# A change to a kernel

A Trainium2 kernel in Tile. Each change is traced through the code before it is run; then its result is given, and at the end why.

## The inputs

From the reference program:

~~~python
kernel_name = 'mk_prb_d2_jaxref_r4_6b225a'
~~~

The reference program's inputs, by name, type and shape:

~~~text
L0_attn_x: float32 [2, 2048, 256]
L0_attn_c_attn_w: float32 [256, 768]
L0_attn_c_attn_b: float32 [768]
L0_attn_c_proj_w: float32 [256, 256]
L0_attn_c_proj_b: float32 [256]
L0_ffn_ln_g: float32 [256]
L0_ffn_ln_b: float32 [256]
L0_ffn_abel_w: float32 [256, 256]
L0_ffn_abel_b: float32 [256]
L0_ffn_gate_w_moe: float32 [256, 8]
L0_ffn_gate_b_moe: float32 [8]
L0_ffn_w1: float32 [8, 256, 1024]
L0_ffn_b1: float32 [8, 1024]
L0_ffn_w2: float32 [8, 1024, 256]
L0_ffn_b2: float32 [8, 256]
L0_ffn_gens: float32 [3, 256, 256]
L0_ffn_mix_w: float32 [512, 1]
L0_ffn_mix_b: float32 [1]
L1_attn_in_proj_w: float32 [1024, 256]
L1_attn_conv_w: float32 [512, 1, 4]
L1_attn_conv_b: float32 [512]
L1_attn_x_proj_w: float32 [48, 512]
L1_attn_dt_proj_w: float32 [512, 16]
L1_attn_dt_proj_b: float32 [512]
L1_attn_A_log: float32 [512, 16]
L1_attn_D: float32 [512]
L1_attn_out_proj_w: float32 [256, 512]
L1_ffn_weight: float32 [256, 256]
L1_ffn_alpha: float32 [1]
L1_ffn_bias: float32 [256]
~~~

## The kernel

This version passes the check below. Parts that the changes do not touch are left out, as marked.

~~~python
from contextlib import ExitStack
import numpy as np
import concourse.bass as bass
import concourse.tile as tile
from concourse import mybir
from concourse.masks import make_identity
from concourse._compat import with_exitstack
F32 = mybir.dt.float32
AF = mybir.ActivationFunctionType
ALU = mybir.AluOpType
AX = mybir.AxisListType
PSUM = bass.MemoryType.PSUM
DRAM = bass.MemoryType.DRAM
P = 128
B = 2
S = 2048
D = 256
NT = B * S // P
TPB = S // P
CH = 512
H = 16
HS = 16
NG = 4
E = 8
# ... lines 25 to 27 left out
NB = DI // P
# ... lines 29 to 32 left out
BIG = 3.0e38
TERMS = 15
THETA = 2.0
SQUARINGS = 18
# ... lines 37 to 39 left out
def _place(table, sizes):
    at = 0
    for name, n in sizes:
        table[name] = (at, at + n)
        at += n
    return at
NCOLS = _place(
    _COLS,
    [
        ("bq", NG),
        ("bk", NG),
# ... lines 51 to 60 left out
NROWS = _place(
    _ROWS,
    [
        ("bv", D),
# ... lines 65 to 69 left out
        ("bias", D),
        ("abel_b", D),
        ("thr", SQUARINGS),
# ... lines 73 to 76 left out
def tile_model(ctx: ExitStack, tc: tile.TileContext, t, out):
    nc = tc.nc
    const = ctx.enter_context(tc.tile_pool(name="const", bufs=1))
# ... lines 80 to 83 left out
    def col(name):
        a, z = _COLS[name]
        return cols[:, a:z]
    def row(name):
        a, z = _ROWS[name]
        return rows[:, a:z]
    ident = const.tile([P, P], F32, name="ident")
    make_identity(nc, ident)
    ones = const.tile([P, P], F32, name="ones")
    nc.gpsimd.memset(ones, 1.0)
    xa = const.tile([P, NT, D], F32, name="xa")
    rot = const.tile([P, 2, D], F32, name="rot")
    def rstd_of(pool, mv, n, name):
        r = pool.tile([P, n], F32, tag="rstd", name=name)
        nc.vector.tensor_scalar(r, mv[:, :, 1], EPS, None, ALU.add)
        nc.scalar.activation(r, r, AF.Sqrt)
        nc.vector.reciprocal(r, r)
        return r
    def stats_of(pool, src, n, name):
        st = pool.tile([P, n, 6], F32, tag="st", name=f"st_{name}")
        mv = pool.tile([P, n, 2], F32, tag="mv", name=f"mv_{name}")
        for i in range(n):
            nc.vector.bn_stats(st[:, i, :], src[:, i, :])
            nc.vector.bn_aggr(mv[:, i, :], st[:, i, :])
        return mv
    def normalised(pool, src, mv, r, n, tag, name):
        y = pool.tile([P, n, D], F32, tag=tag, name=name)
        for i in range(n):
            nc.vector.tensor_scalar(
                y[:, i, :], src[:, i, :], mv[:, i, 0:1], r[:, i : i + 1], ALU.subtract, ALU.mult
            )
        return y
    x_tiles = t["x"].rearrange("(n p) d -> p n d", p=P)
# ... lines 117 to 124 stand in the diff
                name="pa_ps", bufs=4, space=PSUM
            ) as pa_ps:
                for c in range(NCH):
                    xg = xa[:, c * QT : (c + 1) * QT, :]
                    nc.sync.dma_start(xg, x_tiles[:, c * QT : (c + 1) * QT, :])
                for c in range(NCH):
                    xg = xa[:, c * QT : (c + 1) * QT, :]
                    mv = stats_of(pa, xg, QT, f"a{c}")
                    r = rstd_of(pa, mv, QT, f"ra{c}")
                    n1 = normalised(pa, xg, mv, r, QT, "n1", f"n1_{c}")
                    mv2 = stats_of(pa, n1, QT, f"b{c}")
                    r2 = rstd_of(pa, mv2, QT, f"rb{c}")
                    n2 = normalised(pa, n1, mv2, r2, QT, "n2", f"n2_{c}")
                    for k in range(2):
                        p1 = pa_ps.tile([P, CH], F32, tag="tr", name=f"p1_{c}_{k}")
                        p2 = pa_ps.tile([P, CH], F32, tag="tr", name=f"p2_{c}_{k}")
                        for i in range(QT):
                            ds = slice(k * P, (k + 1) * P)
                            nc.tensor.transpose(p1[:, i * P : (i + 1) * P], n1[:, i, ds], ident)
# ... lines 144 to 163 stand in the diff
    eye = pool.tile([P, 2, D], F32, tag="eye", bufs=1, name="eye")
    nc.gpsimd.memset(eye, 0.0)
    for k in range(2):
        nc.gpsimd.tensor_copy(eye[:, k, k * P : (k + 1) * P], ident)
    def product(lt, r, name):
        ps = ps_pool.tile([P, 2, D], F32, tag="misc", name=name)
        for m in range(2):
            for k in range(2):
                nc.tensor.matmul(
                    ps[:, m, :],
                    lhsT=lt[:, k, m * P : (m + 1) * P],
                    rhs=r[:, k, :],
                    start=(k == 0),
                    stop=(k == 1),
                )
        return ps
    def transposed(r, tag, bufs, name):
        ps = ps_pool.tile([P, 2, D], F32, tag="misc", name=f"{name}_ps")
        for m in range(2):
            for k in range(2):
                nc.tensor.transpose(
                    ps[:, k, m * P : (m + 1) * P], r[:, m, k * P : (k + 1) * P], ident
                )
        rt = pool.tile([P, 2, D], F32, tag=tag, bufs=bufs, name=name)
        nc.scalar.copy(rt, ps)
        return rt
    left = None
    for g in range(3):
        a = pool.tile([P, 2, D], F32, tag="ga", bufs=1, name=f"ga{g}")
        nc.sync.dma_start(a, t["gens"][g])
        at = pool.tile([P, 2, D], F32, tag="gat", bufs=1, name=f"gat{g}")
        nc.sync.dma_start(at, t["gens_t"][g])
        ab = pool.tile([P, 2, D], F32, tag="r", bufs=2, name=f"ab{g}")
        nc.scalar.activation(ab, a, AF.Abs)
        ps = ps_pool.tile([P, 2, D], F32, tag="misc", name=f"nrm{g}")
        for k in range(2):
            nc.tensor.matmul(ps[:, 0, :], lhsT=ones, rhs=ab[:, k, :], start=(k == 0), stop=(k == 1))
        norm = pool.tile([P, 1], F32, tag="norm", bufs=1, name=f"norm{g}")
        nc.vector.tensor_reduce(norm, ps[:, 0, :], AX.X, ALU.max)
        yield
        on = pool.tile([P, SQUARINGS], F32, tag="on", bufs=1, name=f"on{g}")
        nc.vector.tensor_scalar(on, row("thr"), norm, None, ALU.is_lt)
        off = pool.tile([P, SQUARINGS], F32, tag="off", bufs=1, name=f"off{g}")
        nc.vector.tensor_scalar(off, on, -0.5, 1.0, ALU.mult, ALU.add)
        down = pool.tile([P, SQUARINGS], F32, tag="down", bufs=1, name=f"down{g}")
        nc.vector.tensor_tensor_scan(down, off, off, 1.0, ALU.mult, ALU.bypass)
        scale = down[:, SQUARINGS - 1 : SQUARINGS]
        nc.vector.tensor_scalar(off, on, -1.0, 1.0, ALU.mult, ALU.add)
        fine = pool.tile([P, 2], F32, tag="fine", bufs=1, name=f"fine{g}")
        nc.vector.tensor_scalar(fine[:, 0:1], norm, NAN_NORM, None, ALU.is_lt)
        nc.vector.reciprocal(fine[:, 1:2], fine[:, 0:1])
        nc.vector.tensor_tensor(fine[:, 0:1], fine[:, 0:1], fine[:, 1:2], ALU.mult)
        nc.vector.tensor_tensor(on[:, 0:1], on[:, 0:1], fine[:, 0:1], ALU.mult)
        nc.vector.tensor_tensor(off[:, 0:1], off[:, 0:1], fine[:, 0:1], ALU.mult)
        yield
        nc.vector.tensor_scalar(at, at, scale, None, ALU.mult)
        nc.vector.tensor_scalar(a, a, scale, 1.0 / TERMS, ALU.mult, ALU.mult)
        r = pool.tile([P, 2, D], F32, tag="r", bufs=2, name=f"r{g}")
        nc.vector.tensor_tensor(r, a, eye, ALU.add)
        yield
        for k in range(TERMS - 1, 0, -1):
            ps = product(at, r, f"h{g}_{k}")
            r = pool.tile([P, 2, D], F32, tag="r", bufs=2, name=f"r{g}_{k}")
            nc.vector.scalar_tensor_tensor(r, ps, 1.0 / k, eye, ALU.mult, ALU.add)
            yield
        rt = transposed(r, "rt", 1, f"rt{g}")
        yield
        for i in range(SQUARINGS):
            j = SQUARINGS - 1 - i
            ps = product(rt, r, f"q{g}_{i}")
            keep = pool.tile([P, 2, D], F32, tag="ga", bufs=1, name=f"keep{g}_{i}")
            nc.scalar.activation(keep, r, AF.Copy, scale=off[:, j : j + 1])
            r = pool.tile([P, 2, D], F32, tag="r", bufs=2, name=f"r{g}_q{i}")
            nc.vector.scalar_tensor_tensor(r, ps, on[:, j : j + 1], keep, ALU.mult, ALU.add)
            yield
            if i < SQUARINGS - 1:
                rt = transposed(r, "rt", 1, f"rt{g}_{i}")
                yield
        if g == 0:
            left = transposed(r, "left", 1, "left0")
        elif g == 1:
            ps = product(r, left, "left1_ps")
            left = pool.tile([P, 2, D], F32, tag="left", bufs=1, name="left1")
            nc.scalar.copy(left, ps)
        else:
            ps = product(left, r, "rot_ps")
            nc.scalar.copy(rot, ps)
        yield
def attention(tc, t, col, row, ident, ones, xn1T, xa, rot):
# ... lines 253 to 454 stand in the diff
    QT = CH // P
    with ExitStack() as ctx:
        mp = ctx.enter_context(tc.tile_pool(name="mo", bufs=1))
        moeT = mp.tile([P, 2, B * S], F32, name="moeT")
        aw = mp.tile([P, 2, D], F32, name="aw")
        nc.sync.dma_start(aw, t["abel_w"])
        with ExitStack() as c1:
            gp = c1.enter_context(tc.tile_pool(name="mo_g", bufs=1))
            wp = c1.enter_context(tc.tile_pool(name="mo_w", bufs=2))
            hp = c1.enter_context(tc.tile_pool(name="mo_h", bufs=2))
            ps_h = c1.enter_context(tc.tile_pool(name="mo_ph", bufs=3, space=PSUM))
            ps_o = c1.enter_context(tc.tile_pool(name="mo_po", bufs=3, space=PSUM))
            ps_m = c1.enter_context(tc.tile_pool(name="mo_pm", bufs=2, space=PSUM))
            gw = gp.tile([P, 2, E], F32, name="gw")
            nc.sync.dma_start(gw, t["gate_w"])
            b2 = gp.tile([E, D], F32, name="b2")
            nc.sync.dma_start(b2, t["b2"])
            ps = ps_m.tile([P, NT, E], F32, tag="misc", name="lg_ps")
            for n in range(NT):
                for k in range(2):
                    nc.tensor.matmul(
                        ps[:, n, :],
                        lhsT=xn2T[:, k, n * P : (n + 1) * P],
                        rhs=gw[:, k, :],
                        start=(k == 0),
                        stop=(k == 1),
                    )
            full = [P, NT, E]
            lg = gp.tile(full, F32, name="lg")
            nc.vector.tensor_tensor(lg, ps, row("gate_b").unsqueeze(1).to_broadcast(full), ALU.add)
            iota = row("iota").unsqueeze(1).to_broadcast(full)
            late = gp.tile([P, E], F32, name="late")
            nc.vector.tensor_scalar(late, row("iota"), float(E), None, ALU.add)
            late = late.unsqueeze(1).to_broadcast(full)
            tmp = gp.tile(full, F32, name="tmp")
            best, picks = [], []
            for i in range(2):
                m = gp.tile([P, NT], F32, name=f"best{i}")
                nc.vector.tensor_reduce(m, lg, AX.X, ALU.max)
                nc.vector.tensor_tensor(
                    tmp, lg, m.unsqueeze(2).to_broadcast(full), ALU.is_equal
                )
                nc.vector.tensor_scalar(tmp, tmp, -float(E), None, ALU.mult)
                nc.vector.tensor_tensor(tmp, tmp, late, ALU.add)
                at = gp.tile([P, NT], F32, name=f"at{i}")
                nc.vector.tensor_reduce(at, tmp, AX.X, ALU.min)
                pick = gp.tile(full, F32, name=f"pick{i}")
                nc.vector.tensor_tensor(
                    pick, iota, at.unsqueeze(2).to_broadcast(full), ALU.is_equal
                )
                best.append(m)
                picks.append(pick)
                if i == 0:
                    nc.vector.tensor_scalar(tmp, pick, -BIG, None, ALU.mult)
                    nc.vector.tensor_tensor(lg, lg, tmp, ALU.add)
            w2nd = gp.tile([P, NT], F32, name="w2nd")
            nc.vector.tensor_tensor(w2nd, best[1], best[0], ALU.subtract)
            nc.scalar.activation(w2nd, w2nd, AF.Exp)
            w1st = gp.tile([P, NT], F32, name="w1st")
            nc.vector.tensor_scalar(w1st, w2nd, 1.0, None, ALU.add)
            nc.vector.reciprocal(w1st, w1st)
            nc.vector.tensor_tensor(w2nd, w2nd, w1st, ALU.mult)
            for pick, wt in zip(picks, (w1st, w2nd)):
                nc.vector.tensor_tensor(pick, pick, wt.unsqueeze(2).to_broadcast(full), ALU.mult)
            nc.vector.tensor_tensor(lg, picks[0], picks[1], ALU.add)
            wT = gp.tile([E, B * S], F32, name="wT")
            for c in range(NCH):
                ps = ps_m.tile([E, CH], F32, tag="misc", name=f"wT_{c}")
                for i in range(QT):
                    nc.tensor.transpose(ps[:, i * P : (i + 1) * P], lg[:, c * QT + i, :], ident)
# ... lines 525 to 527 left out
            nc.gpsimd.affine_select(
                out=one,
                in_=one,
                pattern=[[-1, E], [0, P]],
                compare_op=ALU.not_equal,
                fill=1.0,
                base=0,
                channel_multiplier=1,
            )
            for e in range(E):
# ... lines 538 to 541 left out
                for c in range(NCH):
                    cs = slice(c * CH, (c + 1) * CH)
                    hT = hp.tile([P, NF, CH], F32, tag="hT", name=f"hT_{e}_{c}")
                    for f in range(NF):
                        ph = ps_h.tile([P, CH], F32, tag="h", name=f"h_{e}_{c}_{f}")
                        for k in range(2):
                            nc.tensor.matmul(
                                ph,
                                lhsT=w1[:, k, f * P : (f + 1) * P],
                                rhs=xn2T[:, k, cs],
# ... lines 552 to 554 left out
                        nc.scalar.activation(
                            hT[:, f, :], ph, AF.Gelu, bias=col("b1")[:, e * NF + f : e * NF + f + 1]
                        )
                    pw = ps_m.tile([P, CH], F32, tag="misc", name=f"w_{e}_{c}")
                    nc.tensor.matmul(pw, lhsT=one[:, e, :], rhs=wT[:, cs], start=True, stop=True)
                    wb = hp.tile([P, CH], F32, tag="wb", name=f"wb_{e}_{c}")
                    nc.scalar.copy(wb, pw)
                    for d in range(2):
                        po = ps_o.tile([P, CH], F32, tag="o", name=f"o_{e}_{c}_{d}")
                        for f in range(NF):
                            nc.tensor.matmul(
                                po,
# ... lines 567 to 572 left out
                        nc.vector.tensor_tensor(ow, po, wb, ALU.mult)
                        if e == 0:
                            pb = ps_m.tile([P, CH], F32, tag="misc", name=f"b2_{c}_{d}")
                            nc.tensor.matmul(
                                pb, lhsT=b2[:, d * P : (d + 1) * P], rhs=wT[:, cs], start=True, stop=True
                            )
                            nc.vector.tensor_tensor(moeT[:, d, cs], ow, pb, ALU.add)
                        else:
                            nc.vector.tensor_tensor(moeT[:, d, cs], moeT[:, d, cs], ow, ALU.add)
        with ExitStack() as c2:
            fp = c2.enter_context(tc.tile_pool(name="mo_f", bufs=2))
            ps_f = c2.enter_context(tc.tile_pool(name="mo_pf", bufs=6, space=PSUM))
            W = 4
            for n0 in range(0, NT, W):
                both = fp.tile([P, W, 2, D], F32, tag="both", name=f"both_{n0}")
                for c in range(W // 2):
                    pa = ps_f.tile([P, 2, D], F32, tag="f", name=f"pa_{n0}_{c}")
                    pn = ps_f.tile([P, 2, D], F32, tag="f", name=f"pn_{n0}_{c}")
                    for i in range(2):
                        at = (n0 + 2 * c + i) * P
                        for k in range(2):
                            nc.tensor.matmul(
                                pa[:, i, :],
                                lhsT=xn2T[:, k, at : at + P],
# ... lines 597 to 600 left out
                        nc.tensor.matmul(
                            pa[:, i, :], lhsT=ones[0:1, :], rhs=row("abel_b")[0:1, :], start=False, stop=True
                        )
                        for k in range(2):
                            nc.tensor.matmul(
                                pn[:, i, :],
                                lhsT=moeT[:, k, at : at + P],
                                rhs=rot[:, k, :],
# ... lines 609 to 611 left out
                    nc.scalar.activation(both[:, 2 * c : 2 * c + 2, 0, :], pa, AF.Gelu)
                    nc.vector.tensor_copy(both[:, 2 * c : 2 * c + 2, 1, :], pn)
                mixed = fp.tile([P, W, 2 * D], F32, tag="mixed", name=f"mixed_{n0}")
                nc.vector.tensor_tensor(
                    mixed,
                    both.rearrange("p w s d -> p w (s d)"),
                    row("mix_w").unsqueeze(1).to_broadcast([P, W, 2 * D]),
                    ALU.mult,
                )
                g = fp.tile([P, W], F32, tag="g", name=f"g_{n0}")
                nc.vector.tensor_reduce(g, mixed, AX.X, ALU.add)
                nc.scalar.activation(g, g, AF.Sigmoid, bias=row("mix_b"))
                diff = fp.tile([P, W, D], F32, tag="diff", name=f"diff_{n0}")
                nc.gpsimd.tensor_tensor(diff, both[:, :, 1, :], both[:, :, 0, :], ALU.subtract)
                nc.vector.tensor_tensor(diff, diff, g.unsqueeze(2).to_broadcast([P, W, D]), ALU.mult)
                nc.gpsimd.tensor_tensor(diff, diff, both[:, :, 0, :], ALU.add)
                nc.vector.tensor_tensor(xa[:, n0 : n0 + W, :], xa[:, n0 : n0 + W, :], diff, ALU.add)
def state_space(tc, t, col, row, ident, ones, xa, out_tiles, stats_of, rstd_of):
    nc = tc.nc
    NC = S // CH
    QT = CH // P
    NPER = 2
    with ExitStack() as ctx:
        w = ctx.enter_context(tc.tile_pool(name="ss_w", bufs=1))
        one = ctx.enter_context(tc.tile_pool(name="ss_1", bufs=1))
        two = ctx.enter_context(tc.tile_pool(name="ss_2", bufs=2))
        bcp = ctx.enter_context(tc.tile_pool(name="ss_bc", bufs=2))
        wk = ctx.enter_context(tc.tile_pool(name="ss_k", bufs=5))
        dr = ctx.enter_context(tc.tile_pool(name="ss_d", bufs=2, space=DRAM))
        ps_y = ctx.enter_context(tc.tile_pool(name="ss_py", bufs=1, space=PSUM))
        ps_m = ctx.enter_context(tc.tile_pool(name="ss_pm", bufs=4, space=PSUM))
# ... lines 643 to 651 left out
        nc.scalar.activation(a_neg, col("a_log"), AF.Exp)
        nc.vector.tensor_scalar(a_neg, a_neg, -1.0, None, ALU.mult)
        wt = w.tile([P, 2, D], F32, name="wt")
        nc.sync.dma_start(wt, t["weight"])
        tern = w.tile([P, 2, D], F32, name="tern")
        nc.scalar.activation(tern, wt, AF.Abs)
        part = w.tile([P, 1], F32, name="part")
        nc.vector.tensor_reduce(part, tern, AX.XY, ALU.add)
        ps = ps_m.tile([P, 1], F32, tag="mm", name="absum")
        nc.tensor.matmul(ps, lhsT=ones, rhs=part, start=True, stop=True)
        lim = w.tile([P, 2], F32, name="lim")
        nc.vector.tensor_scalar(lim[:, 0:1], ps, 1.0 / (D * D), 0.7, ALU.mult, ALU.mult)
        nc.vector.tensor_scalar(lim[:, 1:2], lim[:, 0:1], -1.0, None, ALU.mult)
        nc.vector.tensor_scalar(tern, wt, lim[:, 0:1], None, ALU.is_gt)
        nc.vector.tensor_scalar(wt, wt, lim[:, 1:2], None, ALU.is_lt)
        nc.vector.tensor_tensor(tern, tern, wt, ALU.subtract)
        nc.vector.tensor_scalar(tern, tern, row("alpha"), None, ALU.mult)
        mvs, rs = [], []
        for c in range(NT // QT):
            mv = w.tile([P, QT, 2], F32, name=f"mv3_{c}")
            st = one.tile([P, QT, 6], F32, tag="st", bufs=2, name=f"st3_{c}")
            xg = xa[:, c * QT : (c + 1) * QT, :]
            for i in range(QT):
                nc.vector.bn_stats(st[:, i, :], xg[:, i, :])
                nc.vector.bn_aggr(mv[:, i, :], st[:, i, :])
            r = w.tile([P, QT], F32, name=f"r3_{c}")
            nc.vector.tensor_scalar(r, mv[:, :, 1], EPS, None, ALU.add)
            nc.scalar.activation(r, r, AF.Sqrt)
            nc.vector.reciprocal(r, r)
            mvs.append(mv)
            rs.append(r)
        carry, tail = [], []
        for b in range(B):
            cr = w.tile([P, DS, NB], F32, name=f"carry{b}")
            nc.gpsimd.memset(cr, 0.0)
            carry.append(cr)
            tl = w.tile([P, NB, DC - 1], F32, name=f"tail{b}")
            nc.gpsimd.memset(tl, 0.0)
            tail.append(tl)
        def work(name):
            return wk.tile([P, NB, CH], F32, tag="wk", name=name)
        for c in range(NC):
            for b in range(B):
                u = f"{b}_{c}"
                g = b * NC + c
                n0 = g * QT
                xg = xa[:, n0 : n0 + QT, :]
                n3 = one.tile([P, QT, D], F32, tag="n3", name=f"n3_{u}")
                for i in range(QT):
                    nc.vector.tensor_scalar(
# ... lines 702 to 706 left out
                        ALU.mult,
                    )
                nc.gpsimd.tensor_tensor(
                    xg, xg, row("bias").unsqueeze(1).to_broadcast([P, QT, D]), ALU.add
                )
                xnT = two.tile([P, 2, CH], F32, tag="xnT", name=f"xnT_{u}")
                for k in range(2):
                    ps = ps_m.tile([P, CH], F32, tag="mm", name=f"tr_{u}_{k}")
                    for i in range(QT):
                        nc.tensor.transpose(
                            ps[:, i * P : (i + 1) * P], n3[:, i, k * P : (k + 1) * P], ident
                        )
                    nc.scalar.copy(xnT[:, k, :], ps)
# ... lines 720 to 722 left out
                for m in range(2 * NB):
                    ps = ps_m.tile([P, CH], F32, tag="mm", name=f"in_{u}_{m}")
# ... lines 725 to 732 left out
                    if m < NB:
                        nc.scalar.copy(xr[:, m, DC - 1 :], ps)
# ... lines 735 to 737 left out
                for m in range(NB):
                    cw = col("conv_w")[:, m * DC : (m + 1) * DC]
                    nc.vector.tensor_scalar(
# ... lines 741 to 743 left out
                        col("conv_b")[:, m : m + 1],
                        ALU.mult,
                        ALU.add,
                    )
                    for k in range(1, DC):
                        nc.vector.scalar_tensor_tensor(
                            cv[:, m, :], xr[:, m, k : k + CH], cw[:, k : k + 1], cv[:, m, :], ALU.mult, ALU.add
# ... lines 751 to 754 left out
                ps = ps_m.tile([DR + 2 * DS, CH], F32, tag="mm", name=f"xp_{u}")
# ... lines 756 to 764 left out
                for m in range(NB):
                    ps = ps_m.tile([P, CH], F32, tag="mm", name=f"dt_{u}_{m}")
# ... lines 767 to 769 left out
                    nc.scalar.activation(
                        dt[:, m, :], ps, AF.Identity, bias=col("dt_b")[:, m : m + 1]
                    )
                s1, s2 = work(f"s1_{u}"), work(f"s2_{u}")
                nc.vector.scalar_tensor_tensor(s1, dt, -1.0, dt, ALU.mult, ALU.max)
                nc.scalar.activation(s1, s1, AF.Exp, scale=-1.0)
                nc.vector.tensor_scalar(s2, s1, 1.0, None, ALU.add)
# ... lines 777 to 779 left out
                nc.vector.scalar_tensor_tensor(dt, dt, 0.0, s2, ALU.max, ALU.add)
                dx = two.tile([P, NB, CH], F32, tag="dx", name=f"dx_{u}")
                nc.gpsimd.tensor_tensor(dx, dt, xs, ALU.mult)
                y = ps_y.tile([P, NB, CH], F32, tag="y", name=f"y_{u}")
                bc = None
                for n in range(DS):
# ... lines 786 to 794 left out
                    for m in range(NB):
                        nc.scalar.activation(
                            da[:, m, :], dt[:, m, :], AF.Exp, scale=a_neg[:, m * DS + n : m * DS + n + 1]
                        )
                    nc.vector.tensor_tensor(uh, dx, bc[:, 0, i : i + 1, :].to_broadcast(full), ALU.mult)
                    hh = work(f"hh_{u}_{n}")
                    for m in range(NB):
                        nc.vector.tensor_tensor_scan(
                            hh[:, m, :], da[:, m, :], uh[:, m, :], carry[b][:, n, m : m + 1], ALU.mult, ALU.add
                        )
                    nc.scalar.copy(carry[b][:, n, :], hh[:, :, CH - 1])
                    nc.gpsimd.tensor_tensor(hh, hh, bc[:, 1, i : i + 1, :].to_broadcast(full), ALU.mult)
                    for m in range(NB):
                        nc.tensor.matmul(
                            y[:, m, :], lhsT=ident, rhs=hh[:, m, :], start=(n == 0), stop=(n == DS - 1)
# ... lines 810 to 816 left out
                for h in range(2):
                    ps = ps_m.tile([P, 2, D], F32, tag="mm", name=f"out_{u}_{h}")
                    for i in range(2):
                        at = slice((2 * h + i) * P, (2 * h + i + 1) * P)
# ... lines 821 to 840 left out
def _layout(i):
# ... lines 842 to 844 left out
    qkv, qkv_b = f["L0_attn_c_attn_w"], f["L0_attn_c_attn_b"]
# ... lines 846 to 853 left out
    bk = spread(qkv_b[None, D : 2 * D]).reshape(NG, NG, 32)
# ... lines 855 to 909 left out
~~~

## The check

Each version is built for the chip and then run in the instruction-level simulator with its race detector on. The run must end, and the outputs must be finite and agree with the reference within bounds. A version can fail by a data race, a semaphore race, a deadlock, NaN or inf, wrong values, a read of memory that it has not written, or a refusal by the build. The simulator fills memory that was never written with NaN and refuses most reads of bytes that still belong to an earlier tile. Tile gives a tile its slot at its first write; tiles of one tag take their slots in the order in which the code first writes them, while other ready work may be reordered; a deadlock over slots is found when the kernel is built. The race detector takes semaphore waits and drains, with what follows from them, as order. Queue order serves between TensorE's matmuls and transposes, except in the row-tile case below; on another engine it does not order a compute instruction's write after an earlier compute instruction's read, whatever the distance. It also counts as data races, when nothing orders them, two engines on one PSUM bank and 32-partition quadrant, reads included; two matmuls from different row tiles of one tiling mode into one bank and quadrant; and two Pool instructions in which different Q7 cores both read or both write the same 16 partitions, the cores being counted from each operand's start partition. A wait on an engine's compute instruction covers its earlier compute instructions. Most reads of SBUF or PSUM bytes last written under another tensor's name are refused, padding included.

## Change 1, to the kernel above

~~~diff
--- before.py
+++ after.py
@@ -117,8 +117,8 @@
     out_tiles = out.rearrange("(n p) d -> p n d", p=P)
     QT = CH // P
     NCH = NT // QT
-    with tc.tile_pool(name="x2", bufs=1) as x2p:
-        xn2T = x2p.tile([P, 2, B * S], F32, name="xn2T")
+    with tc.tile_pool(name="x2", bufs=1, space=DRAM) as x2p:
+        xn2_d = x2p.tile([P, 2, B * S], F32, name="xn2_d")
         with tc.tile_pool(name="x1", bufs=1) as x1p:
             xn1T = x1p.tile([P, 2, B * S], F32, name="xn1T")
             with tc.tile_pool(name="pa", bufs=2) as pa, tc.tile_pool(
@@ -144,20 +144,27 @@
                             nc.tensor.transpose(p2[:, i * P : (i + 1) * P], n2[:, i, ds], ident)
                         cs = slice(c * CH, (c + 1) * CH)
                         nc.scalar.copy(xn1T[:, k, cs], p1)
+                        x2 = pa.tile([P, CH], F32, tag="x2", name=f"x2_{c}_{k}")
                         nc.vector.tensor_scalar(
-                            xn2T[:, k, cs],
+                            x2,
                             p2,
                             col("ln_g")[:, k : k + 1],
                             col("ln_b")[:, k : k + 1],
                             ALU.mult,
                             ALU.add,
                         )
+                        nc.sync.dma_start(xn2_d[:, k, cs], x2)
                     nc.gpsimd.tensor_tensor(xg, xg, n1, ALU.add)
                     nc.gpsimd.tensor_tensor(
                         xg, xg, row("b_proj").unsqueeze(1).to_broadcast([P, QT, D]), ALU.add
                     )
             attention(tc, t, col, row, ident, ones, xn1T, xa, rot)
-        experts(tc, t, col, row, ident, ones, xn2T, xa, rot)
+        with tc.tile_pool(name="x2s", bufs=1) as x2s:
+            xn2T = x2s.tile([P, 2, B * S], F32, name="xn2T")
+            for c in range(NCH):
+                cs = slice(c * CH, (c + 1) * CH)
+                nc.sync.dma_start(xn2T[:, :, cs], xn2_d[:, :, cs])
+            experts(tc, t, col, row, ident, ones, xn2T, xa, rot)
     state_space(tc, t, col, row, ident, ones, xa, out_tiles, stats_of, rstd_of)
 def exponentials(tc, t, row, ident, ones, pool, ps_pool, rot):
     nc = tc.nc
@@ -253,202 +260,295 @@
     nc = tc.nc
     NJ = S // CH
     QT = CH // P
+    HC = CH // 2
+    BF = mybir.dt.bfloat16
     with ExitStack() as ctx:
         w = ctx.enter_context(tc.tile_pool(name="at_w", bufs=1))
-        qkv = ctx.enter_context(tc.tile_pool(name="at_qkv", bufs=2))
+        qk = ctx.enter_context(tc.tile_pool(name="at_qk", bufs=3))
+        vp = ctx.enter_context(tc.tile_pool(name="at_v", bufs=2))
         pp = ctx.enter_context(tc.tile_pool(name="at_p", bufs=3))
         sm = ctx.enter_context(tc.tile_pool(name="at_s", bufs=2))
         ex = ctx.enter_context(tc.tile_pool(name="at_e", bufs=1))
-        ps_s = ctx.enter_context(tc.tile_pool(name="at_ps", bufs=2, space=PSUM))
-        ps_v = ctx.enter_context(tc.tile_pool(name="at_pv", bufs=2, space=PSUM))
-        ps_m = ctx.enter_context(tc.tile_pool(name="at_pm", bufs=2, space=PSUM))
+        ps_s = ctx.enter_context(tc.tile_pool(name="at_ps", bufs=3, space=PSUM))
+        ps_v = ctx.enter_context(tc.tile_pool(name="at_pv", bufs=1, space=PSUM))
+        ps_m = ctx.enter_context(tc.tile_pool(name="at_pm", bufs=1, space=PSUM))
         wq = w.tile([P, 2, NG, P], F32, name="wq")
         nc.sync.dma_start(wq, t["wq"])
         wk = w.tile([P, 2, NG, P], F32, name="wk")
         nc.sync.dma_start(wk, t["wk"])
         wv = w.tile([P, 2, D], F32, name="wv")
         nc.sync.dma_start(wv, t["wv"])
-        wo = w.tile([P, NG, D], F32, name="wo")
-        nc.sync.dma_start(wo, t["w_proj"])
-        mask = w.tile([P, P], F32, name="mask")
-        nc.gpsimd.memset(mask, 0.0)
-        nc.gpsimd.affine_select(
-            out=mask,
-            in_=mask,
-            pattern=[[-1, P]],
-            compare_op=ALU.is_ge,
-            fill=-BIG / 10,
-            base=0,
-            channel_multiplier=1,
-        )
-        sums = w.tile([P, NG, 32], F32, name="sums")
-        nc.gpsimd.memset(sums, 0.0)
-        nc.gpsimd.affine_select(
-            out=sums,
-            in_=sums,
-            pattern=[[-32, NG], [0, 32]],
-            compare_op=ALU.not_equal,
-            fill=1.0,
-            base=-HS,
-            channel_multiplier=1,
-        )
+        wo = w.tile([P, 2, D], F32, name="wo")
+        for g in range(NG):
+            for j in range(NG):
+                r0 = (g % 2) * NG * HS + j * HS
+                nc.scalar.dma_start(
+                    wo[r0 : r0 + HS, g // 2, :], t["w_proj"][32 * j : 32 * j + HS, g, :]
+                )
+        identb = w.tile([P, P], BF, name="identb")
+        nc.gpsimd.tensor_copy(identb, ident)
+        masks = []
+        for step, name in ((1, "mask_qk"), (-1, "mask_kq")):
+            mask = w.tile([P, P], BF, name=name)
+            nc.gpsimd.memset(mask, 0.0)
+            nc.gpsimd.affine_select(
+                out=mask,
+                in_=mask,
+                pattern=[[-step, P]],
+                compare_op=ALU.is_ge,
+                fill=-BIG / 10,
+                base=0,
+                channel_multiplier=step,
+            )
+            masks.append(mask)
         places = []
         for i in range(2):
             pl = w.tile([P, QT, NG, 32], F32, name=f"place{i}")
             nc.gpsimd.memset(pl, 0.0)
             places.append(pl)
-        background = exponentials(tc, t, row, ident, ones, ex, ps_m, rot)
-        n_steps = 3 * (4 + TERMS - 1 + 2 * SQUARINGS)
-        per_unit = -(-n_steps // (B * NG * NJ))
         def project(b, g):
-            qT = qkv.tile([P, S], F32, tag="qT", name=f"qT_{b}_{g}")
-            kT = qkv.tile([P, S], F32, tag="kT", name=f"kT_{b}_{g}")
-            v = qkv.tile([P, TPB, NG, 32], F32, tag="v", name=f"v_{b}_{g}")
+            u = f"{b}_{g}"
+            qT = qk.tile([P, S], F32, tag="qT", name=f"qT_{u}")
+            kT = qk.tile([P, S], F32, tag="kT", name=f"kT_{u}")
+            made = {"qT": qT, "kT": kT}
+            def steps():
+                for c in range(NJ // 2):
+                    for dst, wt, bias in ((qT, wq, "bq"), (kT, wk, "bk")):
+                        ps = ps_s.tile([P, 2, CH], F32, tag="sc", name=f"{bias}_{u}_{c}")
+                        for h in range(2):
+                            at = b * S + (2 * c + h) * CH
+                            for k in range(2):
+                                nc.tensor.matmul(
+                                    ps[:, h, :],
+                                    lhsT=wt[:, k, g, :],
+                                    rhs=xn1T[:, k, at : at + CH],
+                                    start=(k == 0),
+                                    stop=(k == 1),
+                                )
+                        nc.scalar.activation(
+                            dst[:, 2 * c * CH : (2 * c + 2) * CH],
+                            ps.rearrange("p h c -> p (h c)"),
+                            AF.Identity,
+                            bias=col(bias)[:, g : g + 1],
+                        )
+                        yield
+            return made, steps()
+        def project_v(b, g, made):
+            u = f"{b}_{g}"
+            v = made["v"] = vp.tile([P, TPB, NG, 32], F32, tag="v", name=f"v_{u}")
             nc.gpsimd.memset(v[:, :, :, HS:32], 1.0)
-            for c in range(NJ):
-                for dst, wt, bias in ((qT, wq, "bq"), (kT, wk, "bk")):
-                    ps = ps_m.tile([P, CH], F32, tag="misc", name=f"{bias}_{b}_{g}_{c}")
+            GW = NG * HS
+            ps = ps_s.tile([P, TPB, GW], F32, tag="sc", name=f"vps_{u}")
+            for i in range(TPB):
+                at = b * S + i * P
+                for k in range(2):
+                    nc.tensor.matmul(
+                        ps[:, i],
+                        lhsT=xn1T[:, k, at : at + P],
+                        rhs=wv[:, k, g * GW : (g + 1) * GW],
+                        start=(k == 0),
+                        stop=(k == 1),
+                    )
+            bv = row("bv")[:, g * GW : (g + 1) * GW].rearrange("p (j i) -> p j i", i=HS)
+            for j in range(NG):
+                nc.vector.tensor_tensor(
+                    v[:, :, j, 0:HS],
+                    ps[:, :, j * HS : (j + 1) * HS],
+                    bv[:, j : j + 1, :].to_broadcast([P, TPB, HS]),
+                    ALU.add,
+                )
+        def maxima(b, g, made):
+            qT, kT = made["qT"], made["kT"]
+            for j in range(NJ):
+                u = f"{b}_{g}_{j}"
+                best = sm.tile([P, QT, NG, NJ], F32, tag="best", name=f"best_{u}")
+                for i in range(QT):
+                    qs = slice(j * CH + i * P, j * CH + (i + 1) * P)
+                    for c in range(j + 1):
+                        n = CH if c < j else (i + 1) * P
+                        for pr in range(2):
+                            ps = ps_s.tile([P, 2, CH], F32, tag="sc", name=f"m_{u}_{i}_{c}_{pr}")
+                            for h in range(2):
+                                r0 = 32 * (2 * pr + h)
+                                nc.tensor.matmul(
+                                    ps[:, h, 0:n],
+                                    lhsT=qT[r0 : r0 + 32, qs],
+                                    rhs=kT[r0 : r0 + 32, c * CH : c * CH + n],
+                                    start=True,
+                                    stop=(c < j),
+                                )
+                            if c == j:
+                                for h in range(2):
+                                    nc.tensor.matmul(
+                                        ps[:, h, n - P : n],
+                                        lhsT=identb,
+                                        rhs=masks[0],
+                                        start=False,
+                                        stop=True,
+                                    )
+                            nc.vector.tensor_reduce(
+                                best[:, i, 2 * pr : 2 * pr + 2, c], ps[:, :, 0:n], AX.X, ALU.max
+                            )
+                            if (i, c, pr) == (QT - 1, j, 1):
+                                pl = places[j % 2]
+                                nc.vector.tensor_reduce(
+                                    pl[:, :, :, HS], best[:, :, :, 0 : j + 1], AX.X, ALU.max, negate=True
+                                )
+                                pt = ps_m.tile([P, CH], F32, tag="misc", name=f"mt_{u}")
+                                for q in range(QT):
+                                    nc.tensor.transpose(
+                                        pt[:, q * P : (q + 1) * P],
+                                        pl[:, q].rearrange("p j i -> p (j i)"),
+                                        ident,
+                                    )
+                                js = slice(j * CH, (j + 1) * CH)
+                                nc.vector.tensor_tensor(qT[:, js], qT[:, js], pt, ALU.add)
+                            yield
+        def attend(b, g, made, attn):
+            qT, kT, v = made["qT"], made["kT"], made["v"]
+            def values(j, kb, pr, off, pt, pv):
+                for h in range(2):
+                    for f in range(2):
+                        lo, hi = max(off, f * HC), (f + 1) * HC
+                        if lo < hi:
+                            r0 = 32 * (2 * h + f)
+                            nc.tensor.matmul(
+                                pv[r0 : r0 + 32, pr, lo - f * HC : HC],
+                                lhsT=v[:, kb, 2 * pr + h, :],
+                                rhs=pt[:, h, lo:hi],
+                                start=False,
+                                stop=(kb == (QT * j + 1 if f == 0 else QT * j + 3)),
+                                tile_position=(0, r0),
+                            )
+            def finish(j, pv):
+                u = f"{b}_{g}_{j}"
+                raw = sm.tile([P, 2, HC], F32, tag="raw", name=f"raw_{u}")
+                nc.scalar.copy(raw, pv)
+                tr = ps_m.tile([P, 2, 2, 2, 2, 32], F32, tag="misc", name=f"tr_{u}")
+                for pr in range(2):
                     for k in range(2):
-                        nc.tensor.matmul(
-                            ps,
-                            lhsT=wt[:, k, g, :],
-                            rhs=xn1T[:, k, b * S + c * CH : b * S + (c + 1) * CH],
-                            start=(k == 0),
-                            stop=(k == 1),
-                        )
-                    nc.scalar.activation(
-                        dst[:, c * CH : (c + 1) * CH],
-                        ps,
-                        AF.Identity,
-                        bias=col(bias)[:, g : g + 1],
-                    )
-            GW = NG * HS
-            bv = row("bv")[:, g * GW : (g + 1) * GW].rearrange("p (j i) -> p j i", i=HS)
-            for c in range(2):
-                n = TPB // 2
-                ps = ps_m.tile([P, n, NG, HS], F32, tag="misc", name=f"vps_{b}_{g}_{c}")
-                for i in range(n):
-                    at = b * S + (c * n + i) * P
-                    for k in range(2):
-                        nc.tensor.matmul(
-                            ps[:, i],
-                            lhsT=xn1T[:, k, at : at + P],
-                            rhs=wv[:, k, g * GW : (g + 1) * GW],
-                            start=(k == 0),
-                            stop=(k == 1),
-                        )
-                for j in range(NG):
-                    nc.vector.tensor_tensor(
-                        v[:, c * n : (c + 1) * n, j, 0:HS],
-                        ps[:, :, j, :],
-                        bv[:, j : j + 1, :].to_broadcast([P, n, HS]),
-                        ALU.add,
-                    )
-            return qT, kT, v
-        def maxima(b, g, j, qT, kT):
-            best = sm.tile([P, QT, NG, NJ], F32, tag="best", name=f"best_{b}_{g}_{j}")
-            for i in range(QT):
-                qs = slice(j * CH + i * P, j * CH + (i + 1) * P)
-                for c in range(j + 1):
-                    n = CH if c < j else (i + 1) * P
-                    for pr in range(2):
-                        ps = ps_s.tile([P, 2, CH], F32, tag="sc", name=f"m_{b}_{g}_{j}_{i}_{c}_{pr}")
+                        nc.tensor.transpose(
+                            tr[:, pr, k].rearrange("p h f i -> p (h f i)"),
+                            raw[:, pr, k * P : (k + 1) * P],
+                            ident,
+                        )
+                inv = sm.tile([P, 2, 2, 2, 2], F32, tag="inv", name=f"inv_{u}")
+                nc.vector.reciprocal(inv, tr[:, :, :, :, :, HS])
+                for pr in range(2):
+                    for f in range(2):
+                        n0 = j * QT + 2 * f
+                        c0 = (g * NG + 2 * pr) * HS
+                        nc.vector.tensor_tensor(
+                            attn[:, n0 : n0 + 2, c0 : c0 + 2 * HS].rearrange("p k (h i) -> p k h i", i=HS),
+                            tr[:, pr, :, :, f, 0:HS],
+                            inv[:, pr, :, :, f].unsqueeze(3).to_broadcast([P, 2, 2, HS]),
+                            ALU.mult,
+                        )
+            late = None
+            for j in range(NJ):
+                pv = ps_v.tile([P, 2, HC], F32, tag="pv", name=f"pv_{b}_{g}_{j}")
+                nc.vector.memset(pv, 0.0)
+                for kb in range(QT * (j + 1)):
+                    off = max(0, kb - QT * j) * P
+                    for pr in (1, 0):
+                        ps = ps_s.tile([P, 2, CH], F32, tag="sc", name=f"s_{b}_{g}_{j}_{kb}_{pr}")
+                        pt = pp.tile([P, 2, CH], F32, tag="pt", name=f"p_{b}_{g}_{j}_{kb}_{pr}")
                         for h in range(2):
                             r0 = 32 * (2 * pr + h)
                             nc.tensor.matmul(
-                                ps[:, h, 0:n],
-                                lhsT=qT[r0 : r0 + 32, qs],
-                                rhs=kT[r0 : r0 + 32, c * CH : c * CH + n],
+                                ps[:, h, off:CH],
+                                lhsT=kT[r0 : r0 + 32, kb * P : (kb + 1) * P],
+                                rhs=qT[r0 : r0 + 32, j * CH + off : (j + 1) * CH],
                                 start=True,
-                                stop=True,
+                                stop=(kb < QT * j),
                             )
-                        if c == j:
-                            dg = ps[:, :, n - P : n]
-                            nc.vector.tensor_tensor(
-                                dg, dg, mask.unsqueeze(1).to_broadcast([P, 2, P]), ALU.add
+                        if kb >= QT * j:
+                            for h in range(2):
+                                nc.tensor.matmul(
+                                    ps[:, h, off : off + P],
+                                    lhsT=identb,
+                                    rhs=masks[1],
+                                    start=False,
+                                    stop=True,
+                                )
+                        nc.scalar.activation(
+                            pt[:, :, off:CH], ps[:, :, off:CH], AF.Exp, scale=float(HS) ** -0.5
+                        )
+                        if late is not None:
+                            late()
+                        late = lambda a=(j, kb, pr, off, pt, pv): values(*a)
+                        yield
+                late()
+                late = None
+                finish(j, pv)
+        def output(b, attn):
+            for j in range(NJ):
+                aT = sm.tile([P, 2, CH], F32, tag="aT", bufs=1, name=f"aT_{b}_{j}")
+                for k in range(2):
+                    ps = ps_m.tile([P, CH], F32, tag="misc", name=f"aTp_{b}_{j}_{k}")
+                    for i in range(QT):
+                        nc.tensor.transpose(
+                            ps[:, i * P : (i + 1) * P], attn[:, j * QT + i, k * P : (k + 1) * P], ident
+                        )
+                    nc.scalar.copy(aT[:, k, :], ps)
+                    yield
+                for c in range(2):
+                    po = ps_m.tile([P, 2, D], F32, tag="misc", name=f"po_{b}_{j}_{c}")
+                    for i in range(2):
+                        at = (2 * c + i) * P
+                        for k in range(2):
+                            nc.tensor.matmul(
+                                po[:, i, :],
+                                lhsT=aT[:, k, at : at + P],
+                                rhs=wo[:, k, :],
+                                start=(k == 0),
+                                stop=(k == 1),
                             )
-                        nc.vector.tensor_reduce(
-                            best[:, i, 2 * pr : 2 * pr + 2, c], ps[:, :, 0:n], AX.X, ALU.max
-                        )
-            pl = places[j % 2]
-            nc.vector.tensor_reduce(
-                pl[:, :, :, HS], best[:, :, :, 0 : j + 1], AX.X, ALU.max, negate=True
-            )
-            ps = ps_m.tile([P, CH], F32, tag="misc", name=f"mt_{b}_{g}_{j}")
-            for i in range(QT):
-                nc.tensor.transpose(
-                    ps[:, i * P : (i + 1) * P], pl[:, i].rearrange("p j i -> p (j i)"), ident
-                )
-            qs = slice(j * CH, (j + 1) * CH)
-            nc.vector.tensor_tensor(qT[:, qs], qT[:, qs], ps, ALU.add)
-        def attend(b, g, j, qT, kT, v):
-            pv = ps_v.tile([P, CH], F32, tag="pv", name=f"pv_{b}_{g}_{j}")
-            last = QT * (j + 1) - 1
-            for kb in range(last + 1):
-                off = max(0, kb - QT * j) * P
-                for pr in range(2):
-                    ps = ps_s.tile([P, 2, CH], F32, tag="sc", name=f"s_{b}_{g}_{j}_{kb}_{pr}")
-                    pt = pp.tile([P, 2, CH], F32, tag="pt", name=f"p_{b}_{g}_{j}_{kb}_{pr}")
-                    for h in range(2):
-                        r0 = 32 * (2 * pr + h)
-                        nc.tensor.matmul(
-                            ps[:, h, off:CH],
-                            lhsT=kT[r0 : r0 + 32, kb * P : (kb + 1) * P],
-                            rhs=qT[r0 : r0 + 32, j * CH + off : (j + 1) * CH],
-                            start=True,
-                            stop=True,
-                        )
-                    nc.scalar.activation(
-                        pt[:, :, off:CH], ps[:, :, off:CH], AF.Exp, scale=float(HS) ** -0.5
-                    )
-                    if kb >= QT * j:
-                        dg = pt[:, :, off : off + P]
-                        nc.gpsimd.affine_select(
-                            out=dg,
-                            in_=dg,
-                            pattern=[[0, 2], [1, P]],
-                            compare_op=ALU.is_ge,
-                            fill=0.0,
-                            base=0,
-                            channel_multiplier=-1,
-                        )
-                    for h in range(2):
-                        hj = 2 * pr + h
-                        nc.tensor.matmul(
-                            pv[32 * hj : 32 * hj + 32, off:CH],
-                            lhsT=v[:, kb, hj, :],
-                            rhs=pt[:, h, off:CH],
-                            start=(kb == 0),
-                            stop=(kb == last),
-                        )
-            raw = sm.tile([P, CH], F32, tag="raw", name=f"raw_{b}_{g}_{j}")
-            nc.vector.tensor_copy(raw, pv)
-            den = ps_m.tile([P, CH], F32, tag="misc", name=f"den_{b}_{g}_{j}")
-            nc.tensor.matmul(
-                den, lhsT=sums.rearrange("p j i -> p (j i)"), rhs=raw, start=True, stop=True
-            )
-            inv = sm.tile([P, CH], F32, tag="inv", name=f"inv_{b}_{g}_{j}")
-            nc.vector.reciprocal(inv, den)
-            nc.vector.tensor_tensor(raw, raw, inv, ALU.mult)
-            for c in range(2):
-                po = ps_m.tile([P, 2, D], F32, tag="misc", name=f"po_{b}_{g}_{j}_{c}")
-                for i in range(2):
-                    at = (2 * c + i) * P
-                    nc.tensor.matmul(
-                        po[:, i, :], lhsT=raw[:, at : at + P], rhs=wo[:, g, :], start=True, stop=True
-                    )
-                n0 = b * TPB + j * QT + 2 * c
-                nc.vector.tensor_tensor(xa[:, n0 : n0 + 2, :], xa[:, n0 : n0 + 2, :], po, ALU.add)
-        for b in range(B):
-            for g in range(NG):
-                qT, kT, v = project(b, g)
-                for j in range(NJ):
-                    maxima(b, g, j, qT, kT)
-                    attend(b, g, j, qT, kT, v)
-                    for _ in range(per_unit):
-                        next(background, None)
-        for _ in background:
+                    n0 = b * TPB + j * QT + 2 * c
+                    nc.vector.tensor_tensor(xa[:, n0 : n0 + 2, :], xa[:, n0 : n0 + 2, :], po, ALU.add)
+                    yield
+        groups = [(b, g) for b in range(B) for g in range(NG)]
+        rotate = exponentials(tc, t, row, ident, ones, ex, ps_m, rot)
+        n_units = 2 * QT * NJ * (NJ + 1) // 2
+        rot_every = len(groups) * n_units // (3 * (5 + TERMS - 1 + 2 * SQUARINGS))
+        made, attns, done = {}, {}, []
+        made[0], steps = project(*groups[0])
+        for _ in steps:
             pass
+        tick = 0
+        for s in range(len(groups) + 1):
+            ahead, first, second = iter(()), iter(()), iter(())
+            if s + 1 < len(groups):
+                made[s + 1], ahead = project(*groups[s + 1])
+            if s < len(groups):
+                first = maxima(*groups[s], made[s])
+            if s > 0:
+                b, g = groups[s - 1]
+                if g == 0:
+                    attns[b] = vp.tile([P, TPB, D], F32, tag="attn", bufs=1, name=f"attn_{b}")
+                second = attend(b, g, made[s - 1], attns[b])
+            if s < len(groups):
+                project_v(*groups[s], made[s])
+            for i in range(n_units):
+                next(first, None)
+                next(second, None)
+                if i % (n_units // 6) == n_units // 12:
+                    next(ahead, None)
+                tick += 1
+                if tick % rot_every == 0:
+                    next(rotate, None)
+                elif done and tick % 3 == 0:
+                    if next(done[0], done) is done:
+                        done.pop(0)
+            for x in (first, second, ahead):
+                for _ in x:
+                    pass
+            if s > 0 and groups[s - 1][1] == NG - 1:
+                b = groups[s - 1][0]
+                done.append(output(b, attns[b]))
+        for x in (*done, rotate):
+            for _ in x:
+                pass
 def experts(tc, t, col, row, ident, ones, xn2T, xa, rot):
     nc = tc.nc
     NCH = B * S // CH
~~~

### Trace

1. Hunks, in order.
 - The pool `x2` becomes DRAM. `xn2_d` replaces the resident `xn2T`.
 - Phase A gets the tile `x2` (2 KiB, `pa`, bufs 2) and a DMA to `xn2_d[:, k, cs]`. Before `experts`, `xn2T` is loaded from DRAM by `NCH` DMAs.
 - Attention pools: `at_qk` bufs 3, `at_v` bufs 2, `at_ps` bufs 3, `at_pv` bufs 1, `at_pm` bufs 1.
 - Constants: `wo` is repacked to `[P, 2, D]`, with `identb` and two bf16 masks. `sums` goes away.
 - `project`, `maxima`, `attend` and `output` are generators. `project_v` is a plain function.
 - New `attn` tile (tag "attn", bufs=1), `aT`, and `pv` as `[P, 2, HC]` with a zero memset and matmuls at start=False.
 - A driver loop over `s` interleaves the generators with `tick` and `rot_every`.

2. DRAM staging. `x2` is written by VectorE and stored by `nc.sync.dma_start(xn2_d[:, k, cs], x2)`. NCH = 32/4 = 8 chunks times k = 0, 1 cover all 4096 columns of both planes. The reload reads the same ranges under the name `xn2_d`, and Tile tracks both accesses. This closes.

3. PSUM banks. A `sc` tile is 2*512*4 = 4 KiB, so 2 banks times 3 = 6. `pv` is 2*256*4 = 2 KiB, 1 bank. `misc` is at most 2 KiB, 1 bank. The total is 8 of 8, so it fits. `vps` is 16*64*4 = 4 KiB, and no `ps[:, i]` slice of 256 B crosses a bank.

4. SBUF, in bytes. `xa` 32768, `rot` 2048, `ident` and `ones` 1024, `xn1T` 32768. `at_w`: 4096+4096+2048+2048+256+512+4096 = 17152. `at_qk`: 2 tags*3*8192 = 49152. `at_v`: 16384+16384 = 32768. `at_p`: 12288. `at_s`: 512+4096+256+4096 = 8960. `at_e`: 14336 in large tiles plus 640 in small ones. The sum is 203904. The skill page on SBUF gives about 208 KiB usable, which leaves about 8,900 for `rows` and `cols`. The printed names in `rows` (`bv`, `b_proj`, `bias`, `abel_b` at 256 each, `mix_w` at 512, `thr` 18, and short ones) need about 6.3 KB. `cols` is partly left out and looks like about 1 KB. The total is tight but appears to fit. The exact figure rests on left-out lines.

5. Masks. mask_qk keeps p - i >= 0 (key <= query, queries on partitions). mask_kq keeps i - p >= 0 (keys on partitions). `identb.T @ mask` returns the mask, and -3e37 is finite in bf16. The add comes after a start=True score matmul over the same columns, so the bits are set and it accumulates. Is there a row-tile conflict? The score pair uses K=32 tiles with h=0 and h=1 in different banks. The mask matmul uses the full 128 rows, another tiling mode. The named race does not cover it.

6. `pv` accumulation. `nc.vector.memset(pv, 0.0)` comes first, and every matmul has start=False. Whether bits are set or clear, the first write gives 0+x or x, as the Trainium skill's PSUM page states for the memset idiom on trn2. For j=0, kb=2, off=256: f=0 gives lo=256, hi=256, skipped. f=1 writes columns 0:256. Its stop for f=0 is at kb=1, the last one that writes it. All quadrants write 32 full partitions. Values close.

7. Unit counts. `maxima` yields 2*4*(1+2+3+4) = 80 times. `attend` yields 2*(4+8+12+16) = 80 times. `n_units` = 2*4*4*5//2 = 80. The last `finish(3)` runs in the drain loop. `ahead` has 4 yields, drained within the stage.

8. Slots of `qT`/`kT`/`v`/`pt`. In stage s, qT(s-1), qT(s) and qT(s+1) live in 3 slots, and qT(s-2) had its last read in stage s-1. `v`: v(s-1) and v(s) in 2 slots. `pt`: the values of unit i-1 are issued after exp of unit i, so 2 are live of 3. No stall there.

9. `misc` with one slot. Each user (`product`, `transposed`, `nrm`, `mt`, `tr`, `aTp`, `po`) issues all reads of its tile before it yields or before the next misc tile. On its own this is free of cycles, provided that no reader of a misc tile waits on a later misc tile.

10. Slot of `attn` with one buffer. `attns[b] = vp.tile(..., tag="attn", bufs=1)` is made at s=1 for b=0 and at s=5 for b=1, since groups[4] = (1, 0). attn_0 is read only by `output(0, attns[0])`, appended to `done` after stage 4. A generator issues nothing when it is created. Is `output(0)` issued before the first write of attn_1?
 - That first write is in `finish(0, pv)` of group 4, reached when `attend` resumes after its 8 units of j=0, at i=8 of stage 5.
 - `rot_every` = 8*80 // (3*(5+14+36)) = 640 // 165 = 3.
 - The driver runs `if tick % rot_every == 0: next(rotate, None)`, and otherwise `elif done and tick % 3 == 0`. With `rot_every` = 3 the two conditions are the same, so the elif is never reached as true.
 - Tick 402 (i=1) and 405 (i=4) go to `rotate`. `output(0)` therefore gets no step in any stage. It runs only in the final `for x in (*done, rotate)`.
 Even if it had run on every third tick, only 2 of its 16 steps would precede i=8.

11. The consequence, followed through the slots. attn_1's first write is the `nc.vector.tensor_tensor(attn[...], tr[...], inv[...])` of group 4, j=0. It needs attn_0 released. The release needs every reader of attn_0, the transposes `ps[...] , attn[:, j * QT + i, ...]` into `aTp_0_*`. Could the scheduler hoist those transposes? They write `aTp`, tag "misc", one slot, and tiles of one tag are first written in code order. The misc tile `tr_1_0_0` comes earlier and is held until its reader, that same blocked multiply, has run. So attn_1 waits for attn_0's readers, those wait for the misc slot, and the misc slot waits for the write of attn_1. That is a closed cycle on every schedule.

12. Is attn_0 perhaps releasable earlier? The release depends on all accessors of the tile, and `output(0)` closes over `attns[0]` as created at s=1, so its reads belong to attn_0. No escape.

13. Remaining places. `wo` rows: r0 = (g%2)*64 + 16j takes heads' 16 rows of group g, matching attn's column (g*4+head)*16 split into k planes of 128. `finish`: raw partitions are 32*(2h+f), `tr` is indexed [pr, k, h, f], and block n0 = 4j+2f+k matches. `inv` reads column HS, the ones sum. These values are consistent.

14. Weighing. The slot cycle of step 11 is independent of timing and would be found while the kernel is built. The SBUF total is tight and partly unseen, a lesser risk. No race or wrong value was found ahead of it. The forecast is a deadlock over the single `attn` slot, closed by the single `misc` slot.

Verdict before the run: it deadlocks (chance of passing: 4 in 100).

### Result

The version deadlocked.

~~~text
DeadlockException: Deadlock detected!
Tile attn_1_7422 (needed by I-7643, InstTensorTensor from kernel.py::441) is waiting for a slot of tag 'attn' of pool 'at_v' (bufs=1); all of that tag's slots are held by attn_0_1414.
Tile q2_5_7682 (needed by I-7683, InstMatmult from kernel.py::179) is waiting for a slot of tag 'misc' of pool 'at_pm' (bufs=1); all of that tag's slots are held by tr_1_0_0_7636.
Tile pv_1_1_0_8977 (needed by I-8978, InstMemset from kernel.py::450) is waiting for a slot of tag 'pv' of pool 'at_pv' (bufs=1); all of that tag's slots are held by pv_1_0_3_8384.
Tile raw_1_0_3_8916 (needed by I-8917, InstTensorCopy from kernel.py::426) is waiting for a slot of tag 'raw' of pool 'at_s' (bufs=2); all of that tag's slots are held by raw_1_0_1_7936, raw_1_0_2_8371.
Tile v_1_3_10237 (needed by I-10238, InstMemset from kernel.py::339) is waiting for a slot of tag 'v' of pool 'at_v' (bufs=2); all of that tag's slots are held by v_1_1_7423, v_1_2_8931.
Tile p_1_1_0_1_0_9036 (needed by I-9041, InstActivation from kernel.py::474) is waiting for a slot of tag 'pt' of pool 'at_p' (bufs=3); all of that tag's slots are held by p_1_1_0_0_0_8993, p_1_1_0_0_1_8980, p_1_1_0_1_1_9010.
Tile m_1_2_0_3_0_0_9084 (needed by I-9085, InstMatmult from kernel.py::373) is waiting for a slot of tag 'sc' of pool 'at_ps' (bufs=3); all of that tag's slots are held by s_1_1_0_1_0_9035, s_1_1_0_2_0_9069, s_1_1_0_2_1_9052.
If the tiles on a line above must be live at the same time, raise bufs= for their tag or give some of them another tag.
  line 1006, in kernel: with tile.TileContext(nc) as tc:
~~~

## Trying a fix

Steps 10 and 11 found this: `attn_1_7422` needs the slot of `attn_0_1414`, while `tr_1_0_0_7636` holds `misc`. With `rot_every` = 3, the `elif` never steps `output`. A repair that keeps the tiles as they are must issue all 16 steps before unit i=8 of stage 5; a second `attn` slot exceeds step 4's space.

~~~diff
--- before.py
+++ after.py
@@ -538,6 +538,6 @@
                 if tick % rot_every == 0:
                     next(rotate, None)
-                elif done and tick % 3 == 0:
-                    if next(done[0], done) is done:
+                for _ in range(4):
+                    if done and next(done[0], done) is done:
                         done.pop(0)
             for x in (first, second, ahead):
~~~

Four steps of `output` per unit place all 16 in units i=0 to 3 of stage 5, before `finish` writes `attn_1` at i=8. Each `misc` tile still has its readers issued before the next one, and no reader of a `misc` tile now waits on a later `misc` tile, so no new slot cycle appears. No memory is added. The remaining risk lies in what the deadlock hid: the near-full SBUF total, a race around the mask matmuls or the zeroed `pv`, or a wrong value. These weigh less than the closed cycle. Chance of passing: 77 in 100.

The patched version stopped with an error in the simulator.

~~~text
RuntimeError: I-1492: start=False matmul into pv_0_0_0_1461 outside an open accumulation group in that PSUM bank (none started, already stopped, or the data belongs to another group): missing start=True?
~~~

### A second try, on top of the first

The first fault is gone: the build passes and the simulator runs. Another fault that it hid now shows. I-1492 is a `values` matmul into `pv_0_0_0_1461`. Change 1 prepares `pv` with `nc.vector.memset(pv, 0.0)` and gives every matmul start=False, so no group is ever opened; step 6 took this as sound. In one quadrant `pr` = 1 and `pr` = 0 share the bank, so start=True for each would clear the other's bits, and the stop of `pr` = 1 at its last `kb` comes before the last add of `pr` = 0. The repair tried here is one group per quadrant over all 512 columns: a zero matmul opens it, every value matmul adds, and a zero matmul closes it before `finish`. The mask matmuls already follow an open start=True group.

~~~diff
--- before.py
+++ after.py
@@ -307,4 +307,6 @@
             nc.gpsimd.memset(pl, 0.0)
             places.append(pl)
+        zero = w.tile([P, 32], F32, name="zero")
+        nc.gpsimd.memset(zero, 0.0)
         def project(b, g):
             u = f"{b}_{g}"
@@ -418,7 +420,17 @@
                                 rhs=pt[:, h, lo:hi],
                                 start=False,
-                                stop=(kb == (QT * j + 1 if f == 0 else QT * j + 3)),
+                                stop=False,
                                 tile_position=(0, r0),
                             )
+            def add_zero(pv, first):
+                for r0 in range(0, P, 32):
+                    nc.tensor.matmul(
+                        pv[r0 : r0 + 32, :, :].rearrange("p r c -> p (r c)"),
+                        lhsT=zero,
+                        rhs=wq[:, 0].rearrange("p g m -> p (g m)"),
+                        start=first,
+                        stop=not first,
+                        tile_position=(0, r0),
+                    )
             def finish(j, pv):
                 u = f"{b}_{g}_{j}"
@@ -448,5 +460,5 @@
             for j in range(NJ):
                 pv = ps_v.tile([P, 2, HC], F32, tag="pv", name=f"pv_{b}_{g}_{j}")
-                nc.vector.memset(pv, 0.0)
+                add_zero(pv, True)
                 for kb in range(QT * (j + 1)):
                     off = max(0, kb - QT * j) * P
@@ -481,4 +493,5 @@
                 late()
                 late = None
+                add_zero(pv, False)
                 finish(j, pv)
         def output(b, attn):
~~~

Each quadrant of `pv` now starts at zero with its bits set over all 512 columns, so the values add whatever order `pr` takes, and the group closes after the last one. `zero` times the finite `wq` adds nothing. The new matmuls have the row and column shape of the value matmuls. The risks are 128 more bytes in the near-full SBUF, a stricter group rule, and a race or wrong value in code not yet simulated. Chance of passing: 79 in 100.

The patched version passed the check.

The check passes with both patches. The first alone stopped with the group error; the second was not run alone, and nothing was run on a chip. The first patch cures the deadlock: `output` is now issued four steps per unit, in place of the intended step every third tick, which the `elif` never gave. The second patch only quiets the check: by the Trainium skill's PSUM page the memset form would give the same sums on trn2. "must issue all 16 steps" is too strong: the last read of `attn_0` is in step 14. So is "a zero matmul closes it": no run shows that the closing one is needed. Nor does a run show that a zero matmul must open the group: start=True on only the `pr` = 1 value matmuls at kb=0, the first in each quadrant, was not tried.

## Why change 1 failed

The deciding rule is from the stated check: tiles of one tag are first written in code order, each after the last use of the tile whose slot it takes. Before the change no attention result outlived its chunk: `attend` normalised `raw`, multiplied it by `wo` and added it to `xa` before the next j, so it had no deferred reader.

The second fault has its own rule, from the simulator's message: a start=False matmul written like the `values` matmuls here needs an open accumulation group in its PSUM bank. Before the change, `start=(kb == 0)` opened one in each quadrant over all 512 columns, because `off` is 0 at kb=0, and `stop=(kb == last)` closed it. The change split the columns between `pr` = 0 and 1 and left only a VectorE memset in front, which opens no group. Only the checker objects there.

On a chip. The build stops while the instructions are being ordered, so no program exists and nothing reaches a chip.

The trace in hindsight. The forecast was right, and by the real cause: steps 10 and 11 decided it.

Step 10 has one false count: "only 2 of its 16 steps would precede i=8". Ticks 402, 405 and 408 fall at i = 1, 4 and 7, so it is 3. The conclusion stands. Step 1 calls `project` a generator. It is a plain function that makes `qT` and `kT` and returns `made` with the generator `steps()`. Nothing in the forecast rests on that.

Step 6 is sound on the arithmetic but ends "Values close" without asking whether the simulator takes a start=False matmul with no open group. It does not, and that fault stood behind the deadlock.

Step 4 counts 256 for `inv` and "640 in small ones", which presume slots padded to 128 B. Unpadded they are 128 and 228. Its total also rested on left-out `rows` and `cols` lines. The patched version fits with 128 bytes more, and its run reports no race at the mask matmuls of step 5.

To carry over. When a deferred generator reads a tile whose slot is to be reused, work out on which ticks that generator is really stepped, and whether its last read is emitted before the first write of the tile that takes the slot. Reads emitted later can still be scheduled first, unless something keeps them behind the blocked writer, such as a slot or a result that waits for it, an explicit dependency, a barrier or a control-flow block. For this check, name the matmul that opened the group of each start=False matmul.
